# A change to a kernel

A Trainium2 kernel in raw Bass. Each change is traced through the code before it is run; then its result is given, and at the end why.

## The inputs

From the reference program:

~~~python
kernel_name = 'mk_adaln_ffn_d2_seqx_r4_870a35'
~~~

The reference program's inputs, by name, type and shape:

~~~text
x: float32 [4, 512, 512]
fside_BxSxS_0: float32 [4, 512, 512]
cond_512: float32 [4, 128]
L0_cond_w: float32 [512]
L0_cond_u: float32 [512]
L0_ffn_gate_w: float32 [16, 512]
L0_ffn_w1: float32 [16, 352, 512]
L0_ffn_w2: float32 [16, 512, 352]
L0_ffn_w3: float32 [16, 352, 512]
L0_ffn_sw1: float32 [704, 512]
L0_ffn_sw2: float32 [512, 704]
L0_ffn_sw3: float32 [704, 512]
L1_cond_w: float32 [512]
L1_cond_u: float32 [512]
L1_ffn_w1: float32 [2048, 512]
L1_ffn_b1: float32 [2048]
L1_ffn_ln_g: float32 [2048]
L1_ffn_ln_b: float32 [2048]
L1_ffn_w2: float32 [512, 2048]
L1_ffn_b2: float32 [512]
~~~

## The kernel

This version passes the check below. Parts that the changes do not touch are left out, as marked.

~~~python
from contextlib import ExitStack
import concourse.bass as bass
from concourse import mybir
P = 128
F32 = mybir.dt.float32
F32R = mybir.dt.float32r
BF16 = mybir.dt.bfloat16
I32 = mybir.dt.int32
ALU = mybir.AluOpType
ACT = mybir.ActivationFunctionType
AX_X = mybir.AxisListType.X
B, T, C = 4, 512, 512
CK = C // P
TT = T // P
NT = B * TT
E, TOPK = 16, 2
F = 352
FT = 3
SF = 704
SFT = 6
INNER = 2048
IK = INNER // P
NBLK = (B * T * TOPK + E * (P - 1)) // P
SLOTS = NBLK * P
PIECE = 1024
NPIECE = C * INNER // P // PIECE
ROUND = 12582912.0
EPS = 1e-5
def ds(i, n=1):
    return bass.ds(i, n)
def f32(ap):
    return ap.bitcast(F32)
def build(nc, xT, kT, x, cond, wu, gate, sw13, sw2, w13, w2, w1p, w2p, b1, lng, lnb, b2, out,
          xslots, yslots, yshared, upto=5):
    with ExitStack() as ctx:
# ... lines 36 to 38 left out
        def region(nbytes):
            at = top[0]
            top[0] += nbytes + (-nbytes % 64)
            return at
        def at(name, shape, dt, offset):
            return nc.alloc_sbuf_tensor_at(name, shape, dt, offset=offset)
# ... lines 45 to 49 left out
        def place(offset, tensors):
            got = []
            for name, shape, dt in tensors:
                got.append(at(name, shape, dt, offset))
                offset += size(shape, dt) + (-size(shape, dt) % 64)
            return got, offset
        def keep(name, shape, dt):
            return at(name, shape, dt, region(size(shape, dt)))
        ident = keep("ident", [P, P], F32)
        ident_b = keep("ident_b", [P, P], BF16)
        ones = keep("ones", [P, P], F32)
        decay = keep("decay", [P, 2, B, CK], F32)
        wu_sb = keep("wu_sb", [P, 4, CK], F32)
        ofac = keep("ofac", [P, B], F32)
        probs = keep("probs", [P, NT, E], F32)
# ... lines 65 to 70 stand in the diff
        Ch = region(2 * SFT * T * 4)
        D = region(NT * C * 4)
# ... lines 73 to 79 stand in the diff
            bufs, _ = place(at_, [
                (f"k_in{tag}", [P, 2, T], F32),
                (f"x_in{tag}", [P, 2, T], F32),
                (f"ev{tag}", [P, 2, 2, T], F32),
                (f"uv{tag}", [P, 2, 2, T], F32),
                (f"fw{tag}", [P, 2, T], F32),
# ... lines 86 to 91 stand in the diff
            def __getitem__(self, name):
                if name not in self.made:
                    self.made[name] = self.ctx.enter_context(nc.semaphore(f"{self.tag}_{name}"))
                return self.made[name]
        with ExitStack() as st:
# ... lines 97 to 100 left out
            block = st.enter_context(nc.Block())
            @block.sync
            def _(sp):
                sp.dma_start(cond_sb[:], cond).then_inc(s["small_in"], 16)
                sp.dma_start(wu_sb[:], wu).then_inc(s["small_in"], 16)
            @block.gpsimd
            def _(pool):
                pool.memset(ones[:], 1.0).then_inc(s["tables"], 1)
                pool.memset(ident[:], 0.0).then_inc(s["tables"], 1)
                pool.wait_ge(s["tables"], 2)
                pool.affine_select(out=ident[:], in_=ident[:], compare_op=ALU.not_equal, fill=1.0, base=0,
                                   pattern=[[-1, P]], channel_multiplier=1).then_inc(s["tables"], 1)
                pool.wait_ge(s["tables"], 3)
                pool.tensor_copy(ident_b[:], ident[:]).then_inc(s["tables"], 1)
            @block.tensor
            def _(pe):
                pe.wait_ge(s["small_in"], 32)
                pe.wait_ge(s["tables"], 1)
                pe.matmul(ps_c[:, 0:B], ones[:], cond_sb[:], start=True, stop=True).then_inc(s["cond_sum"], 1)
            @block.scalar
            def _(act):
                act.wait_ge(s["small_in"], 32)
                wv = wu_sb[:].rearrange("p (l k) c -> p l k c", k=2)[:, :, 0, :]
                act.activation(ea[:], wv, ACT.Exp).then_inc(s["exp_w"], 1)
                act.wait_ge(s["exp_w"], 1)
                act.activation(ea[:], ea[:], ACT.Exp, scale=-1.0).then_inc(s["exp_w"], 1)
                act.wait_ge(s["cond_sum"], 1)
                act.activation(tf[:], ps_c[:, 0:B], ACT.Exp, scale=-1.0).then_inc(s["exp_s"], 1)
            @block.vector
            def _(dve):
                dve.wait_ge(s["exp_s"], 1)
                dve.tensor_scalar(tf[:], tf[:], 1.0, None, ALU.add).then_inc(s["tf"], 1)
                dve.wait_ge(s["tf"], 1)
                dve.reciprocal(tf[:], tf[:]).then_inc(s["tf"], 1)
                dve.wait_ge(s["tf"], 2)
                dve.tensor_scalar(dfac[:], tf[:], 0.5, 0.5, ALU.mult, ALU.add).then_inc(s["tf"], 1)
                dve.tensor_scalar(ofac[:], tf[:], 0.2, 0.8, ALU.mult, ALU.add).then_inc(s["tf"], 1)
                dve.wait_ge(s["tf"], 3)
# ... lines 139 to 144 stand in the diff
            def load(sp, b, c, first):
                p = c % 2
                u = CK * b + c
                if not first:
                    sp.wait_ge(s["uv_ready"], u - 1)
# ... lines 150 to 154 left out
            def landed(b, c):
                return 16 * (2 * b + c // 2 + 1)
            def prep_dve(dve, b, c):
                p = c % 2
                dve.wait_ge(s[f"k_in{p}"], landed(b, c))
                dve.tensor_scalar(ev[:, p, 1], k_in[:, p], 30.0, None, ALU.min).then_inc(s["k_clipped"], 1)
                dve.tensor_scalar(uv[:, p, 1], k_in[:, p], wu_sb[:, 2 * layer + 1, c:c + 1], 30.0,
                                  ALU.add, ALU.min).then_inc(s["uk_clipped"], 1)
            def prep_act(act, b, c):
# ... lines 164 to 173 left out
            def prep_pool(pool, b, c):
                p, u = c % 2, CK * b + c
                pool.wait_ge(s["ek_ready"], u + 1)
                pool.tensor_tensor(ev[:, p, 0], ev[:, p, 1], k_in[:, p], ALU.mult).then_inc(s["ev_ready"], 1)
                pool.wait_ge(s["eu_ready"], u + 1)
                pool.tensor_tensor(uv[:, p, 0], uv[:, p, 1], k_in[:, p], ALU.mult).then_inc(s["uv_ready"], 1)
            def mix_dve(dve, b, c, first):
# ... lines 181 to 197 left out
                dve.tensor_tensor(fw[:], fw[:], uv[:, p], ALU.add).then_inc(s["step"], 1)
# ... lines 199 to 204 left out
                    dve.tensor_scalar(fw[:, 1], fw[:, 1], 1e-8, None, ALU.max).then_inc(s["step"], 1)
# ... lines 206 to 218 left out
        with ExitStack() as st:
# ... lines 220 to 234 left out
            ps_t = st.enter_context(nc.psum_tensor("ps_t", [P, TT, P], F32))
            ps_l = st.enter_context(nc.psum_tensor("ps_l", [P, 512], F32))
            ps_u = st.enter_context(nc.psum_tensor("ps_u", [P, 2, 2, T], F32))
            ps_y = st.enter_context(nc.psum_tensor("ps_y", [P, 2, C], F32))
# ... lines 239 to 319 left out
                def hidden(b, f, first):
                    n = SFT * b + f
                    r = rows_of(f)
                    act.wait_ge(s["up_done"], n + 1)
                    act.activation(th[0:r], ps_u[0:r, f % 2, 0], ACT.Tanh, scale=0.5).then_inc(s["tanh"], 1)
                    act.wait_ge(s["hidden"], n + 1)
                    if not first:
                        act.wait_ge(s["down_done"], TT * b)
                    act.activation(hh[0:r, f], hf[0:r], ACT.Copy).then_inc(s["h_hi"], 1)
                def evict(b, t, first):
                    y = TT * b + t
                    act.wait_ge(s["down_done"], y + 1)
                    if not first:
                        act.wait_ge(s[f"y_out{t % 2}"], 16 * (2 * b + t // 2))
                    act.activation(y_sb[:, t % 2], ps_y[:, t % 2], ACT.Copy).then_inc(s["y_evicted"], 1)
# ... lines 335 to 400 left out
            def _(pe):
                def turn(b, c, first_unit, first_batch):
# ... lines 403 to 412 left out
                    for t in range(TT):
                        last = pe.matmul(ps_lg[:, t], m[:, t * P:(t + 1) * P], gate_sb[:, c], start=(c == 0 and t == 0),
# ... lines 415 to 417 left out
                def up(b, f, first):
# ... lines 419 to 424 left out
                    for w in range(2):
                        for c in range(CK):
                            hi, lo = s13h[:, w, c, f * P:f * P + r], s13l[:, w, c, f * P:f * P + r]
                            rh = xh[:, ds(b % 2), c].rearrange("p a t -> p (a t)")
                            rl = xl[:, ds(b % 2), c].rearrange("p a t -> p (a t)")
                            for i, (l_, r_) in enumerate(((hi, rh), (hi, rl), (lo, rh))):
                                last = pe.matmul(ps_u[0:r, f % 2, w], l_, r_, start=(c == 0 and i == 0),
                                                 stop=(c == CK - 1 and i == 2))
                    last.then_inc(s["up_done"], 1)
                def down(b, t, first):
# ... lines 435 to 439 left out
                    for f in range(SFT):
                        r = rows_of(f)
                        hi, lo = hh[0:r, f, t * P:(t + 1) * P], hl[0:r, f, t * P:(t + 1) * P]
                        for i, (l_, r_) in enumerate(((hi, s2h[0:r, f]), (hi, s2l[0:r, f]), (lo, s2h[0:r, f]))):
                            last = pe.matmul(ps_y[:, t % 2], l_, r_, start=(f == 0 and i == 0),
# ... lines 445 to 462 left out
                for f in range(SFT):
                    up(B - 1, f, False)
                for t in range(TT):
                    down(B - 1, t, False)
        if upto < 2:
# ... lines 468 to 513 stand in the diff
                pool.wait_ge(s["tables"], 1)
                pool.affine_select(out=below[:], in_=ones_b[:], compare_op=ALU.is_gt, fill=0.0, base=0,
                                   pattern=[[1, P]], channel_multiplier=-1).then_inc(s["tables"], 1)
                pool.iota(index16[:], pattern=[[1, E]], base=-E, channel_multiplier=0,
                          allow_small_or_imprecise_dtypes=True).then_inc(s["tables"], 1)
                pool.iota(full[:], pattern=[[P, NT]], base=0, channel_multiplier=0,
                          allow_small_or_imprecise_dtypes=True).then_inc(s["tables"], 1)
                pool.iota(block_no[:], pattern=[[1, NBLK + 1]], base=0, channel_multiplier=0,
                          allow_small_or_imprecise_dtypes=True).then_inc(s["tables"], 1)
                pool.wait_ge(s["slots"], 1)
                for t in range(NT):
                    for k in range(TOPK):
# ... lines 526 to 566 stand in the diff
                pe.wait_ge(s["mask"], 1)
                pe.matmul(ps_r[:], below[:], mask[:], start=True, stop=False, skip_group_check=True)
                for t in range(NT - 1):
                    last = pe.matmul(ps_r[:, t + 1:NT], ones_b[:], mask[:, t].unsqueeze(1).to_broadcast([P, NT - 1 - t, E]),
                                     start=False, stop=t == NT - 2, skip_group_check=True)
                for t in range(NT):
                    last = pe.matmul(ps_n[:, 0:E], ones_b[:], mask[:, t], start=t == 0, stop=t == NT - 1)
# ... lines 574 to 586 stand in the diff
                def step(ins):
                    ins.then_inc(s["route"], 1)
                    done[0] += 1
                    dve.wait_ge(s["route"], done[0])
                def over_experts(v):
                    return v.unsqueeze(2).to_broadcast([P, NT, E])
                def over_tiles(v):
# ... lines 594 to 600 stand in the diff
                step(dve.tensor_tensor(probs[:], probs[:], over_experts(top_[:]), ALU.mult))
                dve.wait_ge(s["tables"], 5)
                for k in range(TOPK):
                    step(dve.tensor_reduce(weight[:, k], probs[:], AX_X, ALU.max))
                    step(dve.tensor_tensor(cand[:], probs[:], over_experts(weight[:, k]), ALU.is_equal))
# ... lines 606 to 620 left out
                step(dve.tensor_tensor(rank[:], ps_r[:], over_tiles(first_[:]), ALU.add))
                for k in range(TOPK):
                    step(dve.tensor_tensor(cand[:], chosen[:, k], rank[:], ALU.mult))
                    step(dve.tensor_reduce(slotf[:, k], cand[:], AX_X, ALU.add))
                dve.tensor_copy(slot[:], slotf[:]).then_inc(s["slots"], 1)
# ... lines 626 to 746 stand in the diff
            def _(dve):
                def a_lo(i, p):
                    dve.wait_ge(s["a_hi"], i + 1)
                    dve.tensor_tensor(al[:, p], ps_x[:], f32(ah[:, p]), ALU.subtract).then_inc(s["a_lo"], 1)
# ... lines 751 to 831 stand in the diff
            ("alpha", [P, NT], F32), ("quant1", [P, NT], F32), ("ssq", [P, NT], F32),
            ("amax1", [P, NT], F32), ("half", [P, NT], F32), ("minus1", [P, NT], F32),
            ("consts", [P, 6], F32)])
        with ExitStack() as st:
            s = Sems(st, "g")
            (ya, yb, ysh, xin, sig), end = place(Ch, [
                ("ya", [P, 2, C], F32), ("yb", [P, 2, C], F32), ("ysh", [P, 2, C], F32),
# ... lines 839 to 844 stand in the diff
                for t in range(NT):
                    p = t % 2
                    wait(sp, s["summed"], 3 * (t - 1))
                    sp.dma_start(ysh[:, p], yshared[t]).then_inc(s[f"rows_in{p}"], 16)
                    sp.dma_start(xin[:, p], x[t]).then_inc(s[f"rows_in{p}"], 16)
            @block.gpsimd
            def _(pool):
                pool.memset(half[:], -0.5).then_inc(s["half"], 1)
                for t in range(NT):
                    p = t % 2
                    wait(pool, s["summed"], 3 * (t - 1))
                    for k, dst in enumerate((ya, yb)):
                        pool.indirect_dma_start(dst[:, p], None, yslots, bass.IndirectOffsetOnAxis(
                            ap=slot[:, k, t:t + 1], axis=0)).then_inc(s[f"gathered{p}"], 16)
# ... lines 859 to 864 stand in the diff
                    p = t % 2
                    act.wait_ge(s["summed"], 3 * t + 3)
                    wait(act, s["mixed"], t - 1)
                    act.activation(sig[:, p], x1[:, t], ACT.Sigmoid).then_inc(s["sigmoid"], 1)
                    if t:
                        act.wait_ge(s["mixed"], t)
                        wait(act, s["squared"], t - 1)
                        act.activation(square[:], z1[:, t - 1], ACT.Square, accum_out=ssq[:, t - 1:t]).then_inc(s["squared"], 1)
                act.wait_ge(s["mixed"], NT)
                act.wait_ge(s["squared"], NT - 1)
                act.activation(square[:], z1[:, NT - 1], ACT.Square, accum_out=ssq[:, NT - 1:NT]).then_inc(s["squared"], 1)
            @block.vector
# ... lines 877 to 883 stand in the diff
                    p = t % 2
                    dve.wait_ge(s[f"rows_in{p}"], 32 * (t // 2 + 1))
                    dve.tensor_tensor(x1[:, t], xin[:, p], ysh[:, p], ALU.add).then_inc(s["summed"], 1)
# ... lines 887 to 909 left out
        with ExitStack() as st:
            s = Sems(st, "f")
            big, end = place(Bx, [
# ... lines 913 to 922 left out
            ps_q = st.enter_context(nc.psum_tensor("ps_q", [P, CK, P], BF16))
            ps_i = st.enter_context(nc.psum_tensor("ps_i", [P, INNER], F32))
            ps_k = st.enter_context(nc.psum_tensor("ps_k", [P, 2, IK // 2, P], BF16))
            ps_z = st.enter_context(nc.psum_tensor("ps_z", [P, C], F32))
            block = st.enter_context(nc.Block())
# ... lines 928 to 941 left out
                def step(t, p):
                    if there(t - 1):
                        sp.wait_ge(s["out_ready"], 2 * (t - 1) + 2)
                        sp.dma_start(out[ds(t - 1)].rearrange("a p n -> p (a n)"), out_sb[:, 1 - p]).then_inc(s[f"out{1 - p}"], 16)
# ... lines 946 to 1137 left out
    args.append(nc.dram_tensor("xslots", (SLOTS, C), F32, kind="Internal").ap())
# ... lines 1139 to 1143 left out
~~~

## The check

Each version is built for the chip and then run in the instruction-level simulator with its race detector on. The run must end, and the outputs must be finite and agree with the reference within bounds. A version can fail by a data race, a semaphore race, a deadlock, NaN or inf, wrong values, a read of memory that it has not written, or a refusal by the build. The simulator fills memory that was never written with NaN and refuses most reads of bytes that still belong to an earlier tile.

## Change 1, to the kernel above

~~~diff
--- before.py
+++ after.py
@@ -65,6 +65,10 @@
         weight = keep("weight", [P, TOPK, NT], F32)
         slot = keep("slot", [P, TOPK, NT], I32)
         block_expert = keep("block_expert", [1, NBLK + 1], I32)
+        block_buffer = keep("block_buffer", [1, NBLK + 1], I32)
+        last_use = keep("last_use", [1, E], I32)
+        unit_out = keep("unit_out", [P, B, CK], F32)
+        unit_u = keep("unit_u", [P, B, CK], F32)
         wscale = keep("wscale", [P, 2], F32)
         A = region(2 * 4 * (2 * CK * SF + SFT * C))
         Bx = region(2 * 2 * CK * T * 4)
@@ -73,7 +77,7 @@
         W = region(40960)
         Y = region(2 * C * 4)
         assert top[0] <= nc.sbuf_usable_end, (top[0], nc.sbuf_usable_end)
-        ratio = at("ratio", [P, NT, C], F32, Bx)
+        ratio = at("ratio", [P, B * CK, T], F32, Bx)
         (w1q, w2q), _ = place(W, [("w1q", [P, NPIECE, PIECE], BF16), ("w2q", [P, NPIECE, PIECE], BF16)])
         y_sb = at("y_sb", [P, 2, C], F32, Y)
         def wkv_buffers(tag, at_):
@@ -86,6 +90,9 @@
                 (f"bw{tag}", [P, 2, T], F32),
                 (f"mixed{tag}", [P, 2, T], F32)])
             return bufs
+        def wait(eng, sem, value):
+            if type(value) is not int or value > 0:
+                eng.wait_ge(sem, value)
         class Sems:
             def __init__(self, ctx_, tag):
                 self.ctx, self.tag, self.made = ctx_, tag, {}
@@ -139,6 +146,9 @@
                 dve.wait_ge(s["exp_w"], 2)
                 for b in range(B):
                     dve.tensor_scalar(decay[:, :, b, :], ea[:], dfac[:, b:b + 1], None, ALU.mult).then_inc(s["decay"], 1)
+                dve.wait_ge(s["tf"], 4)
+                dve.tensor_copy(unit_out[:], ofac[:].unsqueeze(2).to_broadcast([P, B, CK])).then_inc(s["decay"], 1)
+                dve.tensor_copy(unit_u[:], wu_sb[:, 3].unsqueeze(1).to_broadcast([P, B, CK])).then_inc(s["decay"], 1)
         def wkv(layer, s, bufs):
             k_in, x_in, ev, uv, fw, bw, mixed = bufs
             with_x = layer == 0
@@ -468,46 +478,29 @@
             return
         with ExitStack() as st:
             s = Sems(st, "r")
-            bufs = wkv_buffers("1", A)
-            load, prep_dve, prep_act, prep_pool, mix_dve = wkv(1, s, bufs)
-            mixed = bufs[-1]
-            (raw, shifted), _ = place(A + 40960, [
-                ("raw", [P, 2, PIECE], F32), ("shifted", [P, 2, PIECE], F32)])
-            tables, _ = place(Ch, [
+            NW = 2 * NPIECE
+            (raw,), _ = place(A, [("raw", [P, NW, PIECE], F32)])
+            tables, end = place(Ch, [
                 ("below", [P, P], BF16), ("ones_b", [P, P], BF16), ("mask", [P, NT, E], BF16),
                 ("index16", [P, E], F32), ("full", [P, NT], F32), ("block_no", [1, NBLK + 1], F32),
                 ("top", [P, NT], F32), ("cand", [P, NT, E], F32), ("chosen", [P, TOPK, NT, E], F32),
                 ("rank", [P, NT, E], F32), ("many", [P, E, NT], F32), ("blocks", [P, E], F32),
                 ("ends", [P, E], F32), ("first", [P, E], F32), ("slotf", [P, TOPK, NT], F32),
                 ("count", [P, E], F32), ("past", [1, NBLK + 1, E], F32), ("owner", [1, NBLK + 1], F32),
-                ("abs_sum", [P, 2 * NPIECE], F32), ("wtotal", [P, 2], F32), ("winv", [P, 2], F32)])
+                ("before", [1, NBLK + 1], F32),
+                ("abs_sum", [P, NW], F32), ("wtotal", [P, 2], F32), ("winv", [P, 2], F32),
+                ("junk2", [P, PIECE], BF16)])
+            assert end <= D
             (below, ones_b, mask, index16, full, block_no, top_, cand, chosen, rank, many, blocks,
-             ends, first_, slotf, count, past, owner, abs_sum, wtotal, winv) = tables
-            ps_t = st.enter_context(nc.psum_tensor("ps_t1", [P, TT, P], F32))
+             ends, first_, slotf, count, past, owner, before, abs_sum, wtotal, winv, junk2) = tables
             ps_r = st.enter_context(nc.psum_tensor("ps_r", [P, NT, E], F32))
             ps_n = st.enter_context(nc.psum_tensor("ps_n", [P, 512], F32))
             ps_w = st.enter_context(nc.psum_tensor("ps_w", [P, 512], F32))
             block = st.enter_context(nc.Block())
-            NW = 2 * NPIECE
-            assert NW == CK * B
-            def source(m):
-                return (w1p if m < NPIECE else w2p)[m % NPIECE]
             @block.sync
             def _(sp):
-                load(sp, 0, 0, True)
-                load(sp, 0, 1, True)
                 for m in range(NW):
-                    if m >= 2:
-                        sp.wait_ge(s["abs_summed"], m - 1)
-                    sp.dma_start(raw[:, m % 2], source(m)).then_inc(s[f"raw_in{m % 2}"], 16)
-                for m in range(NW):
-                    if m < 2:
-                        sp.wait_ge(s["abs_summed"], NW - 1 + m)
-                    else:
-                        sp.wait_ge(s["scaled"], m - 1)
-                    sp.dma_start(raw[:, m % 2], source(m)).then_inc(s[f"raw_in{m % 2}"], 16)
-                    if m + 2 < NW:
-                        load(sp, (m + 2) // CK, (m + 2) % CK, False)
+                    sp.dma_start(raw[:, m], (w1p if m < NPIECE else w2p)[m % NPIECE]).then_inc(s[f"raw_in{m % 4}"], 16)
             @block.gpsimd
             def _(pool):
                 pool.memset(ones_b[:], 1.0).then_inc(s["tables"], 1)
@@ -526,41 +519,21 @@
                         pool.indirect_dma_start(
                             xslots, bass.IndirectOffsetOnAxis(ap=slot[:, k, t:t + 1], axis=0),
                             tok[:, t], None).then_inc(s["scattered"], 16)
-                prep_pool(pool, 0, 0)
-                pool.wait_ge(s["wscale"], 1)
-                for m in range(NW):
-                    if m + 1 < NW:
-                        prep_pool(pool, (m + 1) // CK, (m + 1) % CK)
-                    pool.wait_ge(s[f"raw_in{m % 2}"], 16 * (NW // 2 + m // 2 + 1))
-                    if m >= 2:
-                        pool.wait_ge(s["ternary"], m - 1)
-                    layer_w = m // NPIECE
-                    pool.tensor_scalar(shifted[:, m % 2], raw[:, m % 2], winv[:, layer_w:layer_w + 1], -1.0,
-                                       ALU.mult, ALU.max).then_inc(s["scaled"], 1)
-                    pool.wait_ge(s["scaled"], m + 1)
-                    pool.tensor_scalar(shifted[:, m % 2], shifted[:, m % 2], 1.0, ROUND,
-                                       ALU.min, ALU.add).then_inc(s["rounded"], 1)
                 pool.wait_ge(s["scattered"], 16 * NT * TOPK)
             @block.scalar
             def _(act):
+                act.wait_ge(s["centred"], 1)
+                act.activation(probs[:], probs[:], ACT.Exp).then_inc(s["exped"], 1)
                 for m in range(NW):
-                    act.wait_ge(s[f"raw_in{m % 2}"], 16 * (m // 2 + 1))
-                    act.activation(shifted[:, m % 2], raw[:, m % 2], ACT.Abs,
+                    act.wait_ge(s[f"raw_in{m % 4}"], 16 * (m // 4 + 1))
+                    if m:
+                        act.wait_ge(s["abs_summed"], m)
+                    act.activation(junk2[:], raw[:, m], ACT.Abs,
                                    accum_out=abs_sum[:, m:m + 1]).then_inc(s["abs_summed"], 1)
-                    if m == 1:
-                        act.wait_ge(s["centred"], 1)
-                        act.activation(probs[:], probs[:], ACT.Exp).then_inc(s["exped"], 1)
-                prep_act(act, 0, 0)
-                for u in range(CK * B):
-                    b, c = u // CK, u % CK
-                    if u + 1 < CK * B:
-                        prep_act(act, (u + 1) // CK, (u + 1) % CK)
-                    m = u
+                for m in range(NW):
                     act.wait_ge(s["rounded"], m + 1)
                     wq = (w1q if m < NPIECE else w2q)[:, m % NPIECE]
-                    act.activation(wq, shifted[:, m % 2], ACT.Copy, bias=-ROUND).then_inc(s["ternary"], 1)
-                    act.wait_ge(s["turned"], u + 1)
-                    act.activation(ratio[:, TT * b:TT * b + TT, c * P:(c + 1) * P], ps_t[:], ACT.Copy).then_inc(s["tok_ready"], 1)
+                    act.activation(wq, raw[:, m], ACT.Copy, bias=-ROUND).then_inc(s["ternary"], 1)
             @block.tensor
             def _(pe):
                 pe.wait_ge(s["tables"], 2)
@@ -574,13 +547,6 @@
                 last.then_inc(s["ranked"], 1)
                 pe.wait_ge(s["abs_summed"], NW)
                 pe.matmul(ps_w[:, 0:NW], ones[:], abs_sum[:], start=True, stop=True).then_inc(s["abs_total"], 1)
-                for u in range(CK * B):
-                    pe.wait_ge(s["mixed_ready"], u + 1)
-                    if u > 0:
-                        pe.wait_ge(s["tok_ready"], u)
-                    for t in range(TT):
-                        last = pe.transpose(ps_t[:, t], mixed[:, u % 2, t * P:(t + 1) * P], ident[:])
-                    last.then_inc(s["turned"], 1)
             @block.vector
             def _(dve):
                 done = [0]
@@ -594,7 +560,6 @@
                     return v.unsqueeze(1).to_broadcast([P, NT, E])
                 step(dve.tensor_reduce(top_[:], probs[:], AX_X, ALU.max))
                 dve.tensor_tensor(probs[:], probs[:], over_experts(top_[:]), ALU.subtract).then_inc(s["centred"], 1)
-                prep_dve(dve, 0, 0)
                 dve.wait_ge(s["exped"], 1)
                 step(dve.tensor_reduce(top_[:], probs[:], AX_X, ALU.add))
                 step(dve.reciprocal(top_[:], top_[:]))
@@ -626,121 +591,181 @@
                 step(dve.tensor_tensor(past[:], ends[0:1].unsqueeze(1).to_broadcast([1, NBLK + 1, E]),
                                        block_no[:].unsqueeze(2).to_broadcast([1, NBLK + 1, E]), ALU.is_le))
                 step(dve.tensor_reduce(owner[:], past[:], AX_X, ALU.add))
-                step(dve.tensor_scalar(block_expert[:], owner[:], float(E - 1), None, ALU.min))
+                step(dve.tensor_scalar(owner[:], owner[:], float(E - 1), None, ALU.min))
+                step(dve.tensor_copy(block_expert[:], owner[:]))
+                step(dve.tensor_scalar(before[:], owner[:], 0.5, -0.25, ALU.mult, ALU.add))
+                step(dve.tensor_scalar(before[:], before[:], ROUND, None, ALU.add))
+                step(dve.tensor_scalar(before[:], before[:], ROUND, -2.0, ALU.subtract, ALU.mult))
+                step(dve.tensor_tensor(block_buffer[:], before[:], owner[:], ALU.add))
+                step(dve.tensor_scalar(last_use[:], ends[0:1], 1.0, None, ALU.add))
                 dve.wait_ge(s["abs_total"], 1)
                 step(dve.tensor_reduce(wtotal[:], ps_w[:, 0:NW].rearrange("p (l n) -> p l n", l=2), AX_X, ALU.add))
                 step(dve.tensor_scalar(wscale[:], wtotal[:], 1.0 / (C * INNER), 1e-5, ALU.mult, ALU.max))
-                dve.reciprocal(winv[:], wscale[:]).then_inc(s["wscale"], 1)
-                for u in range(CK * B):
-                    if u + 1 < CK * B:
-                        prep_dve(dve, (u + 1) // CK, (u + 1) % CK)
-                    mix_dve(dve, u // CK, u % CK, u < 2)
+                step(dve.reciprocal(winv[:], wscale[:]))
+                for m in range(NW):
+                    l = m // NPIECE
+                    dve.tensor_scalar(raw[:, m], raw[:, m], winv[:, l:l + 1], -1.0, ALU.mult, ALU.max).then_inc(s["scaled"], 1)
+                    if m:
+                        dve.wait_ge(s["scaled"], m)
+                        dve.tensor_scalar(raw[:, m - 1], raw[:, m - 1], 1.0, ROUND, ALU.min, ALU.add).then_inc(s["rounded"], 1)
+                dve.wait_ge(s["scaled"], NW)
+                dve.tensor_scalar(raw[:, NW - 1], raw[:, NW - 1], 1.0, ROUND, ALU.min, ALU.add).then_inc(s["rounded"], 1)
         if upto < 3:
             return
         with ExitStack() as st:
             s = Sems(st, "e")
             NU, ND = CK, FT
+            PER = 3
             (wuh, wul, wdh, wdl), end = place(A, [
                 ("wuh", [P, 2, CK, 2 * F], F32R), ("wul", [P, 2, CK, 2 * F], F32R),
                 ("wdh", [P, 2, FT, C], F32R), ("wdl", [P, 2, FT, C], F32R)])
-            (rawu, rawd, rows_in, hid, gatev), end = place(Ch, [
+            assert end <= Bx
+            (rawu, rawd, rows_in, hid, gatev, ah, al, bh, bl, ev, uv, fw, bw), end = place(Ch, [
                 ("rawu", [P, CK, 2 * F], F32), ("rawd", [P, FT, C], F32), ("rows_in", [P, 2, C], F32),
-                ("hid", [P, FT * P], F32), ("gatev", [P, F], F32)])
-            assert end <= D
-            (ah, al, bh, bl), _ = place(D, [
+                ("hid", [P, FT * P], F32), ("gatev", [P, F], F32),
                 ("ah", [P, 2, CK, P], F32R), ("al", [P, 2, CK, P], F32R),
-                ("bh", [P, FT, P], F32R), ("bl", [P, FT, P], F32R)])
+                ("bh", [P, FT, P], F32R), ("bl", [P, FT, P], F32R),
+                ("ev1", [P, 2, T], F32),
+                ("uv1", [P, 2, T], F32),
+                ("fw1", [P, 2, T], F32), ("bw1", [P, 2, T], F32)])
+            assert end <= W, (end, W)
+            (k_in, zeros), end = place(W + 32768, [("k_in1", [P, 2, T], F32), ("zeros", [P, 1], F32)])
+            assert end <= Y
             ps_x = st.enter_context(nc.psum_tensor("ps_x", [P, CK, P], F32))
             ps_h = st.enter_context(nc.psum_tensor("ps_h", [P, 4, P], F32))
             ps_1 = st.enter_context(nc.psum_tensor("ps_1", [P, 512], F32))
             ps_3 = st.enter_context(nc.psum_tensor("ps_3", [P, 512], F32))
             ps_o = st.enter_context(nc.psum_tensor("ps_o", [P, 2, C], F32))
             block = st.enter_context(nc.Block())
+            decay1 = decay[:, 1].rearrange("p b c -> p (b c)")
+            out1 = unit_out[:].rearrange("p b c -> p (b c)")
+            u1 = unit_u[:].rearrange("p b c -> p (b c)")
+            k_units = kT.rearrange("b c p t -> (b c) p t")
+            NUNIT = B * CK
+            assert PER * NUNIT >= NBLK > PER * (NUNIT - 1)
             def rows(j):
                 return min(P, F - j * P)
             def every_block(eng, body):
-                for i in range(4):
-                    body(i, i % 2, i >= 1, i >= 2)
-                with eng.Fori(2, NBLK // 2) as j:
-                    body(2 * j, 0, True, True)
-                    body(2 * j + 1, 1, True, True)
-                if NBLK % 2:
-                    body(NBLK - 1, 0, True, True)
+                R = 2 * PER
+                for i in range(R):
+                    body(i, i % 2, i // PER, i % PER)
+                with eng.Fori(1, NBLK // R) as j:
+                    for i in range(R):
+                        body(R * j + i, i % 2, 2 * j + i // PER, i % PER)
+                for i in range(R * (NBLK // R), NBLK):
+                    body(i, i % 2, i // PER, i % PER)
+            def is_first(i):
+                return type(i) is int and i == 0
+            def is_last(i):
+                return type(i) is int and i == NBLK - 1
             @block.sync
             def _(sp):
-                def body(i, p, one_before, two_before):
-                    if two_before:
-                        sp.wait_ge(s["x_turned"], i - 1)
-                    sp.dma_start(rows_in[:, p], xslots[ds(i * P, P)]).then_inc(s[f"rows_in{p}"], 16)
-                    e = sp.value_load(block_expert[0:1, ds(i)], min_val=0, max_val=E - 1)
+                def weights(e, first):
                     for j in range(NU):
-                        if one_before:
-                            sp.wait_ge(s["wu_lo"], NU * (i - 1) + j + 1)
+                        if not first:
+                            sp.wait_ge(s["wu_lo"], NU * (e - 1) + j + 1)
                         sp.dma_start(rawu[:, j], w13[ds(e), j].rearrange("a p n -> p (a n)")).then_inc(s[f"wu_in{j}"], 16)
                     for j in range(ND):
-                        if one_before:
-                            sp.wait_ge(s["wd_lo"], ND * (i - 1) + j + 1)
+                        if not first:
+                            sp.wait_ge(s["wd_lo"], ND * (e - 1) + j + 1)
                         sp.dma_start(rawd[0:rows(j), j], w2[ds(e), j * P:j * P + rows(j)].rearrange("a p n -> p (a n)")).then_inc(s[f"wd_in{j}"], 16)
-                every_block(sp, body)
+                weights(0, True)
+                with sp.Fori(1, E) as e:
+                    weights(e, False)
             @block.gpsimd
             def _(pool):
-                def body(i, p, one_before, two_before):
+                def piece(e, raw_, hi, lo, landed, name):
+                    pool.wait_ge(landed, 16 * (e + 1))
+                    pool.tensor_tensor(hi, raw_, zeros[0:raw_.shape[0]].to_broadcast(list(raw_.shape)), ALU.add).then_inc(s[name + "_hi"], 1)
+                def expert(e, p, two_before):
+                    for j in range(NU):
+                        pool.wait_ge(s[f"wu_in{j}"], 16 * (e + 1))
+                        if j == 0 and two_before:
+                            used = pool.value_load(last_use[0:1, ds(e - 2)], min_val=1, max_val=NBLK + 1)
+                            pool.wait_ge(s["up_done"], used)
+                        pool.tensor_tensor(wuh[:, p, j], rawu[:, j], zeros[:].to_broadcast([P, 2 * F]), ALU.add).then_inc(s["wu_hi"], 1)
+                        pool.wait_ge(s["wu_hi"], NU * e + j + 1)
+                        pool.tensor_tensor(wul[:, p, j], rawu[:, j], f32(wuh[:, p, j]), ALU.subtract).then_inc(s["wu_lo"], 1)
                     for j in range(ND):
                         r = rows(j)
-                        pool.wait_ge(s["wd_hi"], ND * i + j + 1)
+                        pool.wait_ge(s[f"wd_in{j}"], 16 * (e + 1))
+                        if j == 0 and two_before:
+                            used = pool.value_load(last_use[0:1, ds(e - 2)], min_val=1, max_val=NBLK + 1)
+                            pool.wait_ge(s["down_done"], used)
+                        pool.tensor_tensor(wdh[0:r, p, j], rawd[0:r, j], zeros[0:r].to_broadcast([r, C]), ALU.add).then_inc(s["wd_hi"], 1)
+                        pool.wait_ge(s["wd_hi"], ND * e + j + 1)
                         pool.tensor_tensor(wdl[0:r, p, j], rawd[0:r, j], f32(wdh[0:r, p, j]), ALU.subtract).then_inc(s["wd_lo"], 1)
-                every_block(pool, body)
-            def split_up_act(act, i, p, two_before):
-                for j in range(NU):
-                    act.wait_ge(s[f"wu_in{j}"], 16 * (i + 1))
-                    if j == 0 and two_before:
-                        act.wait_ge(s["up_done"], i - 1)
-                    act.activation(wuh[:, p, j], rawu[:, j], ACT.Copy).then_inc(s["wu_hi"], 1)
-            def split_down_act(act, i, p, two_before):
-                for j in range(ND):
-                    r = rows(j)
-                    act.wait_ge(s[f"wd_in{j}"], 16 * (i + 1))
-                    if j == 0 and two_before:
-                        act.wait_ge(s["down_done"], i - 1)
-                    act.activation(wdh[0:r, p, j], rawd[0:r, j], ACT.Copy).then_inc(s["wd_hi"], 1)
+                pool.memset(zeros[:], 0.0).then_inc(s["zeros"], 1)
+                pool.wait_ge(s["zeros"], 1)
+                pool.wait_ge(s["wd_lo"], ND)
+                expert(1, 1, False)
+                with pool.Fori(1, E // 2) as j:
+                    expert(2 * j, 0, True)
+                    expert(2 * j + 1, 1, True)
             @block.scalar
             def _(act):
+                def rows_load(i, p, first):
+                    if not first:
+                        act.wait_ge(s["x_turned"], i - 1)
+                    act.dma_start(rows_in[:, p], xslots[ds(i * P, P)]).then_inc(s[f"rows_in{p}"], 16)
+                def k_load(u, p, first):
+                    if not first:
+                        act.wait_ge(s["uv_ready"], u - 1)
+                    act.dma_start(k_in[:, p], k_units[ds(u)].rearrange("a p t -> p (a t)")).then_inc(s[f"k_in{p}"], 16)
+                def exps(u):
+                    act.wait_ge(s["clipped"], 2 * u + 1)
+                    act.activation(ev[:, 1], ev[:, 1], ACT.Exp).then_inc(s["exped"], 1)
+                    act.wait_ge(s["clipped"], 2 * u + 2)
+                    act.activation(uv[:, 1], uv[:, 1], ACT.Exp).then_inc(s["exped"], 1)
                 def a_hi(i, p, two_before):
                     act.wait_ge(s["x_turned"], i + 1)
                     if two_before:
-                        act.wait_ge(s["up_done"], i - 1)
+                        act.wait_ge(s["up_done"], i)
                     act.activation(ah[:, p], ps_x[:], ACT.Copy).then_inc(s["a_hi"], 1)
-                def b_hi(i, first):
+                def b_hi(i):
                     act.wait_ge(s["h_turned"], i + 1)
-                    if not first:
-                        act.wait_ge(s["down_done"], i)
+                    if not is_first(i):
+                        act.wait_ge(s["down_done"], i + 1)
                     act.activation(bh[:], ps_h[:, 0:FT], ACT.Copy).then_inc(s["b_hi"], 1)
-                def evict(i, p, two_before):
-                    act.wait_ge(s["down_done"], i + 1)
-                    if two_before:
+                def evict(i, p):
+                    act.wait_ge(s["down_done"], i + 2)
+                    if type(i) is not int or i >= 2:
                         act.wait_ge(s[f"y_out{p}"], 8 * (i - p))
                     act.activation(y_sb[:, p], ps_o[:, p], ACT.Copy).then_inc(s["y_evicted"], 1)
                     act.wait_ge(s["y_evicted"], i + 1)
                     act.dma_start(yslots[ds(i * P, P)], y_sb[:, p]).then_inc(s[f"y_out{p}"], 16)
-                def body(i, p, one_before, two_before):
-                    last = type(i) is int and i == NBLK - 1
-                    if one_before:
-                        b_hi(i - 1, type(i) is int and i == 1)
-                    if not last:
-                        a_hi(i + 1, 1 - p, one_before)
-                        split_up_act(act, i + 1, 1 - p, one_before)
-                    act.wait_ge(s["up_done"], i + 1)
+                def body(i, p, u, part):
+                    if not is_first(i):
+                        b_hi(i - 1)
+                    if not is_last(i):
+                        a_hi(i + 1, 1 - p, not is_first(i))
+                    if part == 0 and type(u) is not int or type(u) is int and part == 0 and 1 <= u < NUNIT - 1:
+                        k_load(u + 1, (part_parity(p, part) + 1) % 2, False)
+                    act.wait_ge(s["up_done"], i + 2)
                     act.activation(gatev[:], ps_1[:, 0:F], ACT.Silu).then_inc(s["silu"], 1)
-                    if one_before:
-                        evict(i - 1, 1 - p, type(i) is not int or i >= 3)
-                    if not last:
-                        split_down_act(act, i + 1, 1 - p, one_before)
+                    if not is_first(i):
+                        evict(i - 1, 1 - p)
+                    if not (type(i) is int and i >= NBLK - 2):
+                        rows_load(i + 2, p, False)
+                    if part == PER - 1:
+                        exps(u + 1)
+                def part_parity(p, part):
+                    return (p - part) % 2
+                for p in range(2):
+                    rows_load(p, p, True)
+                    k_load(p, p, True)
+                for j in range(NU):
+                    act.wait_ge(s[f"wu_in{j}"], 16)
+                    act.activation(wuh[:, 0, j], rawu[:, j], ACT.Copy).then_inc(s["wu_hi"], 1)
+                for j in range(ND):
+                    r = rows(j)
+                    act.wait_ge(s[f"wd_in{j}"], 16)
+                    act.activation(wdh[0:r, 0, j], rawd[0:r, j], ACT.Copy).then_inc(s["wd_hi"], 1)
                 a_hi(0, 0, False)
-                split_up_act(act, 0, 0, False)
-                split_down_act(act, 0, 0, False)
+                exps(0)
                 every_block(act, body)
-                b_hi(NBLK - 1, False)
-                evict(NBLK - 1, (NBLK - 1) % 2, True)
+                b_hi(NBLK - 1)
+                evict(NBLK - 1, (NBLK - 1) % 2)
                 act.wait_ge(s["y_out0"], 16 * ((NBLK + 1) // 2))
                 act.wait_ge(s["y_out1"], 16 * (NBLK // 2))
             @block.vector
@@ -751,81 +776,137 @@
                 def b_lo(i):
                     dve.wait_ge(s["b_hi"], i + 1)
                     dve.tensor_tensor(bl[:], ps_h[:, 0:FT], f32(bh[:]), ALU.subtract).then_inc(s["b_lo"], 1)
-                def w_lo(i, p):
-                    for j in range(NU):
-                        dve.wait_ge(s["wu_hi"], NU * i + j + 1)
-                        dve.tensor_tensor(wul[:, p, j], rawu[:, j], f32(wuh[:, p, j]), ALU.subtract).then_inc(s["wu_lo"], 1)
-                def body(i, p, one_before, two_before):
-                    last = type(i) is int and i == NBLK - 1
-                    if one_before:
-                        b_lo(i - 1)
-                    if not last:
-                        a_lo(i + 1, 1 - p)
-                        w_lo(i + 1, 1 - p)
+                def hidden(i):
                     dve.wait_ge(s["silu"], i + 1)
-                    if one_before:
+                    if not is_first(i):
                         dve.wait_ge(s["h_turned"], i)
                     dve.tensor_tensor(hid[:, 0:F], gatev[:], ps_3[:, 0:F], ALU.mult).then_inc(s["hidden"], 1)
-                dve.memset(hid[:, F:FT * P], 0.0).then_inc(s["padded"], 1)
+                STEPS = 8
+                def clip(u, p):
+                    dve.wait_ge(s[f"k_in{p}"], 8 * (u - p) + 16)
+                    dve.tensor_scalar(ev[:, 1], k_in[:, p], 30.0, None, ALU.min).then_inc(s["clipped"], 1)
+                    dve.tensor_scalar(uv[:, 1], k_in[:, p], u1[:, ds(u)], 30.0, ALU.add, ALU.min).then_inc(s["clipped"], 1)
+                def scan(u, to, j, back):
+                    d = decay1[:, ds(u)].to_broadcast([P, T])
+                    o, i_ = (to[:, j, ::-1], ev[:, j, ::-1]) if back else (to[:, j], ev[:, j])
+                    dve.tensor_tensor_scan(o, d, i_, 0.0, ALU.mult, ALU.add).then_inc(s["step"], 1)
+                def early(u, p, part):
+                    if part == 0:
+                        dve.wait_ge(s["exped"], 2 * u + 1)
+                        dve.tensor_tensor(ev[:, 0], ev[:, 1], k_in[:, p], ALU.mult).then_inc(s["ev_ready"], 1)
+                        scan(u, fw, 1, False)
+                        dve.wait_ge(s["ev_ready"], u + 1)
+                        scan(u, fw, 0, False)
+                    if part == 1:
+                        scan(u, bw, 0, True)
+                        dve.wait_ge(s["step"], STEPS * u + 4)
+                        dve.scalar_tensor_tensor(out=fw[:, :, 0:T - 1], in0=bw[:, :, 1:T], scalar=decay1[:, ds(u)],
+                                                 in1=fw[:, :, 0:T - 1], op0=ALU.mult, op1=ALU.add).then_inc(s["step"], 1)
+                    if part == 2:
+                        dve.wait_ge(s["step"], STEPS * u + 7)
+                        dve.reciprocal(fw[:, 1], fw[:, 1]).then_inc(s["step"], 1)
+                def late(u, p, part):
+                    if part == 0:
+                        scan(u, bw, 1, True)
+                    if part == 1:
+                        dve.wait_ge(s["exped"], 2 * u + 2)
+                        dve.tensor_tensor(uv[:, 0], uv[:, 1], k_in[:, p], ALU.mult).then_inc(s["uv_ready"], 1)
+                        dve.wait_ge(s["uv_ready"], u + 1)
+                        dve.wait_ge(s["step"], STEPS * u + 5)
+                        dve.tensor_tensor(fw[:], fw[:], uv[:], ALU.add).then_inc(s["step"], 1)
+                        dve.wait_ge(s["step"], STEPS * u + 6)
+                        dve.tensor_scalar(fw[:, 1], fw[:, 1], 1e-8, None, ALU.max).then_inc(s["step"], 1)
+                    if part == 2:
+                        dve.wait_ge(s["step"], STEPS * u + 8)
+                        dve.scalar_tensor_tensor(out=ratio[:, ds(u)].rearrange("p a t -> p (a t)"), in0=fw[:, 0],
+                                                 scalar=out1[:, ds(u)], in1=fw[:, 1],
+                                                 op0=ALU.mult, op1=ALU.mult).then_inc(s["ratio"], 1)
+                        if type(u) is not int or u < NUNIT - 1:
+                            clip(u + 1, 1 - p)
+                def body(i, p, u, part):
+                    pu = (p - part) % 2
+                    if not is_first(i):
+                        b_lo(i - 1)
+                    if not is_last(i):
+                        a_lo(i + 1, 1 - p)
+                    if part == 0 and not is_first(u):
+                        dve.wait_ge(s["ratio"], u)
+                    early(u, pu, part)
+                    hidden(i)
+                    late(u, pu, part)
+                dve.memset(hid[:, F:FT * P], 0.0).then_inc(s["up_done"], 1)
+                dve.memset(hid[:, 0:F], 0.0).then_inc(s["down_done"], 1)
+                for j in range(NU):
+                    dve.wait_ge(s["wu_hi"], j + 1)
+                    dve.tensor_tensor(wul[:, 0, j], rawu[:, j], f32(wuh[:, 0, j]), ALU.subtract).then_inc(s["wu_lo"], 1)
+                for j in range(ND):
+                    r = rows(j)
+                    dve.wait_ge(s["wd_hi"], j + 1)
+                    dve.tensor_tensor(wdl[0:r, 0, j], rawd[0:r, j], f32(wdh[0:r, 0, j]), ALU.subtract).then_inc(s["wd_lo"], 1)
                 a_lo(0, 0)
-                w_lo(0, 0)
+                clip(0, 0)
                 every_block(dve, body)
                 b_lo(NBLK - 1)
+                early(NUNIT - 1, (NUNIT - 1) % 2, PER - 1)
+                late(NUNIT - 1, (NUNIT - 1) % 2, PER - 1)
             @block.tensor
             def _(pe):
-                def turn_x(i, p, first):
+                def turn_x(i, p):
                     pe.wait_ge(s[f"rows_in{p}"], 8 * (i - p) + 16)
-                    if not first:
+                    if not is_first(i):
                         pe.wait_ge(s["a_lo"], i)
                     for c in range(CK):
                         last = pe.transpose(ps_x[:, c], rows_in[:, p, c * P:(c + 1) * P], ident[:])
                     last.then_inc(s["x_turned"], 1)
-                def turn_h(i, first):
+                def turn_h(i):
                     pe.wait_ge(s["hidden"], i + 1)
-                    if not first:
+                    if not is_first(i):
                         pe.wait_ge(s["b_lo"], i)
                     for f in range(FT):
                         last = pe.transpose(ps_h[:, f], hid[:, f * P:(f + 1) * P], ident[:])
                     last.then_inc(s["h_turned"], 1)
+                def owner_of(i):
+                    return (pe.value_load(block_expert[0:1, ds(i)], min_val=0, max_val=E - 1),
+                            pe.value_load(block_buffer[0:1, ds(i)], min_val=0, max_val=1))
                 def up(i, p):
+                    e, q = owner_of(i)
                     pe.wait_ge(s["a_lo"], i + 1)
                     for c in range(CK):
-                        pe.wait_ge(s["wu_lo"], NU * i + c + 1)
+                        pe.wait_ge(s["wu_lo"], NU * e + c + 1)
                         for w, ps in enumerate((ps_1, ps_3)):
-                            hi, lo = wuh[:, p, c, w * F:(w + 1) * F], wul[:, p, c, w * F:(w + 1) * F]
+                            hi, lo = (v[:, ds(q), c, w * F:(w + 1) * F].rearrange("p a n -> p (a n)") for v in (wuh, wul))
                             for n, (l_, r_) in enumerate(((ah, hi), (ah, lo), (al, hi))):
                                 last = pe.matmul(ps[:, 0:F], l_[:, p, c], r_, start=(c == 0 and n == 0),
                                                  stop=(c == CK - 1 and n == 2))
                     last.then_inc(s["up_done"], 1)
-                def down(i, p, two_before):
+                def down(i, p):
+                    e, q = owner_of(i)
                     pe.wait_ge(s["b_lo"], i + 1)
-                    pe.wait_ge(s["wd_lo"], ND * (i + 1))
-                    if two_before:
+                    pe.wait_ge(s["wd_lo"], ND * e + ND)
+                    if type(i) is not int or i >= 2:
                         pe.wait_ge(s["y_evicted"], i - 1)
                     for f in range(FT):
                         r = rows(f)
-                        for n, (l_, r_) in enumerate(((bh, wdh), (bh, wdl), (bl, wdh))):
-                            last = pe.matmul(ps_o[:, p], l_[0:r, f], r_[0:r, p, f], start=(f == 0 and n == 0),
+                        hi, lo = (v[0:r, ds(q), f].rearrange("p a n -> p (a n)") for v in (wdh, wdl))
+                        for n, (l_, r_) in enumerate(((bh, hi), (bh, lo), (bl, hi))):
+                            last = pe.matmul(ps_o[:, p], l_[0:r, f], r_, start=(f == 0 and n == 0),
                                              stop=(f == FT - 1 and n == 2))
                     last.then_inc(s["down_done"], 1)
-                def body(i, p, one_before, two_before):
-                    if not (type(i) is int and i == NBLK - 1):
-                        turn_x(i + 1, 1 - p, False)
-                    if one_before:
-                        turn_h(i - 1, type(i) is int and i == 1)
+                def body(i, p, u, part):
+                    if not is_last(i):
+                        turn_x(i + 1, 1 - p)
+                    if not is_first(i):
+                        turn_h(i - 1)
                     up(i, p)
-                    if one_before:
-                        down(i - 1, 1 - p, type(i) is not int or i >= 3)
-                pe.wait_ge(s["padded"], 1)
-                turn_x(0, 0, True)
+                    if not is_first(i):
+                        down(i - 1, 1 - p)
+                pe.wait_ge(s["up_done"], 1)
+                turn_x(0, 0)
                 every_block(pe, body)
-                turn_h(NBLK - 1, False)
-                down(NBLK - 1, (NBLK - 1) % 2, True)
+                turn_h(NBLK - 1)
+                down(NBLK - 1, (NBLK - 1) % 2)
         if upto < 4:
             return
-        def wait(eng, sem, value):
-            if type(value) is not int or value > 0:
-                eng.wait_ge(sem, value)
         (x1, z1), end = place(A, [("x1", [P, NT, C], F32), ("z1", [P, NT, C], F32)])
         assert end <= Bx
         (alpha, quant1, ssq, amax1, half, minus1, consts), _ = place(Y, [
@@ -839,6 +920,7 @@
                 ("xin", [P, 2, C], F32), ("sig", [P, 2, C], F32)])
             assert end <= D
             (square, inv, rstd1), _ = place(D, [("square", [P, C], F32), ("inv", [P, NT], F32), ("rstd1", [P, NT], F32)])
+            ps_r = st.enter_context(nc.psum_tensor("ps_r4", [P, 2, CK, P], F32))
             block = st.enter_context(nc.Block())
             @block.sync
             def _(sp):
@@ -859,6 +941,13 @@
                 pool.wait_ge(s["mean_square"], 1)
                 pool.wait_ge(s["half"], 1)
                 pool.tensor_tensor(rstd1[:], ssq[:], half[:], ALU.pow).then_inc(s["rstd"], 1)
+            @block.tensor
+            def _(pe):
+                for t in range(NT):
+                    wait(pe, s["mixed"], t - 1)
+                    for c in range(CK):
+                        last = pe.transpose(ps_r[:, t % 2, c], ratio[:, CK * (t // TT) + c, (t % TT) * P:(t % TT + 1) * P], ident[:])
+                    last.then_inc(s["ratio_turned"], 1)
             @block.scalar
             def _(act):
                 for t in range(NT):
@@ -877,7 +966,8 @@
             def _(dve):
                 def mix(t):
                     dve.wait_ge(s["sigmoid"], t + 1)
-                    dve.tensor_tensor(z1[:, t], sig[:, t % 2], ratio[:, t], ALU.mult).then_inc(s["mixed"], 1)
+                    dve.wait_ge(s["ratio_turned"], t + 1)
+                    dve.tensor_tensor(z1[:, t], sig[:, t % 2], ps_r[:, t % 2].rearrange("p c n -> p (c n)"), ALU.mult).then_inc(s["mixed"], 1)
                     dve.wait_ge(s["mixed"], t + 1)
                     dve.tensor_reduce(amax1[:, t:t + 1], z1[:, t], AX_X, ALU.max, apply_absolute_value=True).then_inc(s["amax"], 1)
                 for t in range(NT):
~~~

### Trace

**Step 1. Hunks in order.**
- Kept region: adds `block_buffer`, `last_use`, `unit_out`, `unit_u`. `ratio` becomes `[P, B*CK, T]` at `Bx`, and `wait` moves up.
- First block: two copies fill `unit_out` and `unit_u`.
- Phase r: layer-1 mixing is removed. `raw` becomes 16 pieces in `A`, loaded with no waits onto `raw_in0..3`. Scaling moves to DVE, and `before`, `block_buffer` and `last_use` are computed.
- Phase e: weights load once per expert, Pool splits them, and layer-1 mixing is interleaved three blocks per unit. `up_done` and `down_done` are offset by one.
- Phase g: PE transposes `ratio` into `ps_r4`, and `mix` reads PSUM.

**Step 2. Space.** Large regions: A 69632, Bx 32768, Ch 24576, D 32768, W 40960, Y 4096, together 204800. Small kept tensors as printed: 512+256+512+128+64+64+1024+128+128+192+192+64+64+64+64 = 3456. The sum is 208256 against about 212992, leaving 4736 bytes. The starting value of `top` is left out. `ratio` is 16·512·4 = 32768, exactly Bx. `raw` is 65536, inside A. The e tables sum to 52096, inside Ch+D = 57344. `k_in1` and `zeros` end at W+36928; `w1q` and `w2q` end at W+32768, so nothing overlaps.

**Step 3. Constants.** `dve.wait_ge(s["tf"], 4)` covers `ofac`, the fourth `tf` increment. `wu_sb[:, 3]` is index 2·1+1, the layer-1 u row, and its load precedes `exp_s` through ACT. Both copies read ordered bytes.

**Step 4. Raw loads in phase r.** The writer is
`sp.dma_start(raw[:, m], ...).then_inc(s[f"raw_in{m % 4}"], 16)`
in a loop over m = 0..15 with no wait between issues. The reader is
`act.wait_ge(s[f"raw_in{m % 4}"], 16 * (m // 4 + 1))`.
For m=0 ACT waits for `raw_in0` ≥ 16. By then SP may have issued m = 0, 4, 8 and 12, all adding to `raw_in0`. Can something other than m=0 supply those sixteen? The Trainium skill's DMA page says each participating engine posts its own +1, that completion is not FIFO per issuing engine, and that two DMAs in flight on one semaphore let a wait pass before the first has landed. So fifteen increments from m=0 and one from m=4 satisfy the wait while part of `raw[:, 0]` is absent. The same holds for m=4 at 32 and m=8 at 48. Only the waits at 64 (m=12..15) need every increment.

**Step 5. Does another line order those loads?** The removed code had `sp.wait_ge(s["abs_summed"], m - 1)` and, in the second pass, a wait on `scaled`. Each parity's semaphore then had one load in flight. With sixteen private slots in `raw` the buffer-reuse reason for those waits went, and the waits went too, but the semaphores were not made private. `act.wait_ge(s["abs_summed"], m)` orders ACT only. No line holds SP between m and m+4. The wait at m=0 can be met by different increments on ordinary schedules, so this suspicion stands.

**Step 6. Rest of phase r.** `junk2` rewrites are held by `abs_summed`. DVE edits `raw` after `abs_total`, which follows all sixteen sums. Rounding of m-1 waits for `scaled` ≥ m, and ACT waits for `rounded` ≥ m+1. For `block_buffer`, owner 0 gives round(-0.25)=0 and buffer 0; owner 1 gives 0 and 1; owner 2 gives 1 and 0; owner 3 gives 1 and 1. Parity is right.

**Step 7. Expert loop counts.** NBLK = 6128//128 = 47, R = 6. The prologue is i=0..5, `Fori(1, 7)` gives 6..41, the tail 42..46. Units are 0..15, with unit 15 having parts 0 and 1 inside and part 2 after the loop.
- `up_done` starts at 1 from the DVE memset, which PE awaits before anything. `up_done` ≥ i+2 means block i is done, and `a_hi` waits i, meaning i-2 is done.
- `down_done` is likewise shifted. PE's first `down` follows DVE's `b_lo(0)`, issued after the memset.
- `last_use` = ends+1 matches this offset.

**Step 8. Weights.** ACT and DVE split expert 0. Pool waits for `wd_lo` ≥ 3, so the writers of `wu_hi` and `wu_lo` change hands in order. For e=1, j=0, Pool waits for `wu_hi` ≥ 5: four from ACT and one of its own. Is a deadlock possible? Pool's `wd` of e waits for `down` of the last block of e-2, which comes after `up` of the next block. With e-1 empty that `up` needs `wu` of e, already split. Only two adjacent empty experts would close a cycle; the printed lines do not show the routing, and 4096 assignments over 16 experts make it improbable.

**Step 9. Interleaved mixing.** Steps per unit: two forward scans, late `bw` 1 (third), `bw` 0 (fourth), combine (fifth), add (sixth), max (seventh), reciprocal (eighth). The waits at 8u+4 through 8u+8 match. Reuse of `fw` is held by `ratio` ≥ u. `k_load(u+1)` waits for `uv_ready` ≥ u, which ends the reads of unit u-1 in that buffer. `k_in{p}` carries one load at a time, unlike `raw_in`. `exps(u+1)` follows the `clip` in part 2, issued after `hidden(i)`, and ACT has already done `silu(i)`, so no cycle appears.

**Step 10. Phase g.** `ps_r4` is two banks. PE rewrites bank t%2 after `mixed` ≥ t-1, so `mix(t-2)` has read it. `mix` waits for `ratio_turned` ≥ t+1 and takes one PSUM input. Units 4·(t//4)+c and column block t%4 select the right tokens.

**Step 11. Weighing.** The expert loop and phase g trace clean under ordinary routing. The unordered sharing of `raw_in0..3` is met early, at ACT's first `raw_in` wait in phase r, and needs no special data. A detector of ambiguous waits should report it before any stale read shows. Remaining doubt is whether the simulator treats one queue's DMAs as completing in order. The forecast is a semaphore race.

Verdict before the run: it fails with a semaphore race (chance of passing: 33 in 100).

### Result

The version failed with a semaphore race.

~~~text
SemaphoreRace: Activation (I-2425) waits for semaphore $145 r_raw_in0 >= 16, which can be met by SP (I-2298) (incremented it to 16) and also by SP (I-2306) (incremented it to 48): on hardware the wait may pass after either.
~~~

## Trying a fix

Steps 4 and 5 found this fault. SP (I-2298) brings `r_raw_in0` to 16 for m=0. SP (I-2306) brings it to 48, hence is m=8, the third load counted there. A repair must hold load m until the wait for m-4 has passed. Pacing on `abs_summed` does so without new semaphores.

~~~diff
--- before.py
+++ after.py
@@ -501,4 +501,5 @@
             def _(sp):
                 for m in range(NW):
+                    wait(sp, s["abs_summed"], m - 3)
                     sp.dma_start(raw[:, m], (w1p if m < NPIECE else w2p)[m % NPIECE]).then_inc(s[f"raw_in{m % 4}"], 16)
             @block.gpsimd
~~~

Load m now follows the sum of piece m-4, and that sum follows ACT's wait on the same semaphore, so each of `raw_in0` to `raw_in3` has one load in flight. Loads 0 to 3 start unheld, and ACT's sum of m-4 never needs load m, so no cycle appears. No space or semaphore is added. The remaining risk is a second fault in the expert loop, whose offset counts and two-engine increments have not yet been shown clean by a run. Chance of passing: 77 in 100.

The patched version passed the check.

The patched version passes, so no second fault showed in phase e or phase g; it was not run on a chip. The patch cures the fault: load m is issued only after ACT has summed piece m-4, so each `raw_in` semaphore has one load in flight. It gives up the unheld issue of m = 4 to 15, which now also stand behind ACT's wait on `centred`. The sixteen slots and the single load of each piece remain. The fix section's "must" is too strict: it would also do to issue load m only after all sixteen increments of load m-4 have arrived, or to give each load a semaphore of its own.

## Why change 1 failed

The message gives the deciding rule, and the Trainium skill's DMA page the mechanism: each engine posts its own +1, completion is not FIFO per issuing engine, and two DMAs in flight on one semaphore let a wait pass early. Before the change, each reload of a parity waited on `abs_summed` or `scaled`. On a chip ACT could sum stale bytes of `raw`, which the page reports observing in a test program; not run for this kernel.

The trace in hindsight. Steps 4 and 5 decided it, and both hold: loads with no wait between them share a semaphore, and the waits that kept one in flight per parity were removed. The result settles step 11's doubt whether the simulator takes one queue's DMAs as completing in order: it does not.

Step 8's possible deadlock with two adjacent empty experts rests on routing that the printed lines do not show. The patched version still splits `wu` before `wd` and waits on `down_done`, so that condition stands there too; the pass shows only that the tested routing does not meet it. Step 2's total rests on a left-out starting value of `top`; the patched version keeps the same regions and was built.

To carry over. When a change gives each DMA its own buffer slot and drops the reuse waits, check whether several loads in flight still share one semaphore. If they do, a wait that leaves out the increments of a load ordered neither after the wait nor after the increments it counts does not show which load landed.
